# A change to a kernel

A Trainium2 kernel in raw Bass. Each change is traced through the code before it is run; then its result is given, and at the end why.

## The inputs

From the reference program:

~~~python
kernel_name = 'mk_gnn_ffn_d2_gnn_r8_d0b781'
~~~

The reference program's inputs, by name, type and shape:

~~~text
x: float32 [2500, 256]
src: int32 [80000]
dst: int32 [80000]
edge_type_8: int32 [80000]
L0_gnn_basis: float32 [4, 256, 256]
L0_gnn_comp: float32 [8, 4]
L0_gnn_loop_weight: float32 [256, 256]
L0_gnn_bias_param: float32 [256]
L0_ffn_attention_mask: float32 [8, 1, 1, 512]
L0_ffn_wr: float32 [256, 1]
L0_ffn_br: float32 [1]
L0_ffn_w1: float32 [256, 1024]
L0_ffn_b1: float32 [1024]
L0_ffn_w2: float32 [1024, 256]
L0_ffn_b2: float32 [256]
L1_gnn_g0: float32 [256]
L1_gnn_b0: float32 [256]
L1_gnn_W1a: float32 [256, 256]
L1_gnn_b1a: float32 [256]
L1_gnn_g1: float32 [256]
L1_gnn_bt1: float32 [256]
L1_gnn_W1b: float32 [256, 256]
L1_gnn_b1b: float32 [256]
L1_gnn_W2a: float32 [256, 256]
L1_gnn_b2a: float32 [256]
L1_gnn_g2: float32 [256]
L1_gnn_bt2: float32 [256]
L1_gnn_W2b: float32 [256, 256]
L1_gnn_b2b: float32 [256]
L1_ffn_sW1: float32 [256, 256]
L1_ffn_sb1: float32 [256]
L1_ffn_sW2: float32 [256, 128]
L1_ffn_sb2: float32 [128]
L1_ffn_sW3: float32 [128, 256]
L1_ffn_sb3: float32 [256]
L1_ffn_eW1: float32 [4, 256, 128]
L1_ffn_eb1: float32 [4, 128]
L1_ffn_eW2: float32 [4, 128, 64]
L1_ffn_eb2: float32 [4, 64]
L1_ffn_eW3: float32 [4, 64, 256]
L1_ffn_eb3: float32 [4, 256]
L1_ffn_gW: float32 [256, 4]
L1_ffn_gb: float32 [4]
~~~

## The kernel

This version passes the check below. Parts that the changes do not touch are left out, as marked.

~~~python
from contextlib import ExitStack
import concourse.bass as bass
from concourse import mybir
F32 = mybir.dt.float32
BF16 = mybir.dt.bfloat16
I32 = mybir.dt.int32
U16 = mybir.dt.uint16
ALU = mybir.AluOpType
ACT = mybir.ActivationFunctionType
AX = mybir.AxisListType.X
P = 128
N = 2500
D = 256
KD = D // P
E = 80000
TP = 125
NT = N // TP
TG = 4
G = NT // TG
GN = TP * TG
CH = E // P
CJ = CH // TP
U = 4
PRE = U
PAD = PRE + CH + 3 * U
R = 8
NB = 4
H = 1024
HM = H // P
KEEP = 1249
EPS = 1e-5
NE = 4
EH1, EH2 = 128, 64
FAR = 4096.0
PARTS = 3
EXACT = 254.0
AB_ACT, AB_DVE = (0, 2, 4), (1, 3)
AB = 5
TB = 8
M3 = ((7, 5, 6), (2, 3, 4))
BLOCKS = [(0, 8), (8, 16), (16, 20)]
class Count:
    def __init__(self, sem):
        self.sem, self.base, self.k, self.reg, self.per = sem, 0, 0, None, 0
    def step(self, ins):
        ins.then_inc(self.sem, 1)
        self.k += 1
        return self.at(self.k)
    def at(self, k):
        return self.base + k if self.reg is None else self.reg * self.per + (self.base + k)
    def enter(self, reg, per):
        self.base, self.k, self.reg, self.per = self.base + self.k, 0, reg, per
    def leave(self, trips):
        assert self.k == self.per, (self.k, self.per)
        self.base, self.k, self.reg = self.base + trips * self.per, 0, None
def gnn_ffn_kernel(nc, a, out, h_table, x_table):
    with ExitStack() as ctx:
        def sb(name, shape, dt=F32):
            return ctx.enter_context(nc.sbuf_tensor(name, shape, dt))
        def sem(name):
            return ctx.enter_context(nc.semaphore(name))
        bank = [ctx.enter_context(nc.psum_tensor(f"bank{i}", [P, 512], F32)) for i in range(8)]
        bank16 = [b[:, :].bitcast(BF16) for b in bank]
        class Area:
            def __init__(self, name, words):
                self.t, self.words, self.n = sb(name, [P, words]), words, 0
            def take(self, words, parts=P, dt=None):
                v = self.t[0:parts, self.n:self.n + words]
                self.n += words
                assert self.n <= self.words, (self.n, self.words)
                return v if dt is None else v.bitcast(dt)
            def anew(self, at=0):
                self.n = at
                return self
        NH = N // 2
        X = sb("X", [TP, NT, D])
# ... lines 77 to 80 left out
        ident = sb("ident", [P, P])
        ident16 = sb("ident16", [P, P], BF16)
        ones = sb("ones", [P, P])
# ... lines 84 to 88 left out
        tile_lo = sb("tile_lo", [NT, 1])
        tile_hi = sb("tile_hi", [NT, 1])
        earlier = sb("earlier", [TP, TG * NE * NE])
        src_of = sb("src_of", [P, PAD], I32)
        dst_of = sb("dst_of", [P, PAD])
        rng = sb("rng", [1, 3 * NT], I32)
# ... lines 95 to 108 left out
        comp_bc = sb("comp_bc", [P, R * NB])
# ... lines 110 to 112 left out
        cmax = sb("cmax", [TP, 2, CJ])
        lohi = sb("lohi", [NT, 2])
# ... lines 115 to 123 left out
        W0 = adj.take(KD * (R + 1) * D).rearrange("p (k n) -> p k n", k=KD)
        basis = adj.take(NB * KD * D).rearrange("p (b k o) -> p b k o", b=NB, k=KD)
        hst = adj.take(2 * R * D, TP).rearrange("p (u n) -> p u n", u=2)
        pT0 = adj.take(KD * GN).rearrange("p (k n) -> p k n", k=KD)
        edge_i = adj.take(3 * CJ * P, TP, I32).rearrange("p (a n) -> p a n", a=3)
        edge_f = adj.take(3 * CJ * P, TP).rearrange("p (a n) -> p a n", a=3)
        spread = adj.take(2 * CH, TP).rearrange("p (a n) -> p a n", a=2)
        near = adj.take(CH, NT)
        chunk_no = adj.take(CH, NT)
        bias_row = adj.take(D, 1)
        lo_row = adj.take(2 * NT, 1)
# ... lines 135 to 142 left out
        hrow_of = mid.take(PAD, P, I32)
        agg = low.anew().take(NT * D, TP).rearrange("p (t d) -> p t d", t=NT)
        AT = adj.anew().take(NT * NH, TP, BF16).rearrange("p (t n) -> p t n", t=NT)
        at_flat = adj.anew().take(NT * NH, TP, BF16)
        XT = rows.anew().take(KD * N).rearrange("p (k n) -> p k n", k=KD)
        mid.anew()
        WB = mid.take(N)
# ... lines 150 to 158 left out
        Y = rows.anew().take(NT * D, TP).rearrange("p (t d) -> p t d", t=NT)
        Ys = mid.anew().take(PARTS * NT * D // 2, TP, BF16).rearrange("p (t s d) -> p t s d", s=PARTS, t=NT)
        ZT = mid.anew(mid.words - KD * N).take(KD * N).rearrange("p (g k n) -> p g k n", g=G, k=KD)
# ... lines 162 to 186 left out
        sb3_row, gb_row = adj.take(D, 1), adj.take(NE, 1)
        small = adj.take(8 * TG * NE, TP).rearrange("p (i n) -> p i n", i=8)
        pair = adj.take(2 * TG * NE * NE, TP).rearrange("p (i n) -> p i n", i=2)
        ld_edges, ld_x, ld_w0 = sem("ld_edges"), sem("ld_x"), sem("ld_w0")
        ld_small, ld_ffn, ld_gin, ld_moe = sem("ld_small"), sem("ld_ffn"), sem("ld_gin"), sem("ld_moe")
        consts = sem("consts")
        dve_order = sem("dve_order")
        dve_passed, sp_passed, pool_passed = sem("dve_passed"), sem("sp_passed"), sem("pool_passed")
        edges_f, edges_t, edges_ev = sem("edges_f"), sem("edges_t"), sem("edges_ev")
        spread_ok, spread_bc, lohi_ok, lohi_t, rng_ok = (sem(n) for n in (
            "spread_ok", "spread_bc", "lohi_ok", "lohi_t", "rng_ok"))
        ln_var, ln_rstd, ln_nrm, ln_t, ln_ev, ln_kept = (sem(n) for n in (
            "ln_var", "ln_rstd", "ln_nrm", "ln_t", "ln_ev", "ln_kept"))
        w0_ok, h_mm, h_act, h_dve, hst_free, h_stored, table_ok = (sem(n) for n in (
            "w0_ok", "h_mm", "h_act", "h_dve", "hst_free", "h_stored", "table_ok"))
        hst_dma = [sem(f"hst_dma{i}") for i in range(2)]
        used, hot, slot_ok = sem("used"), sem("hot"), sem("slot_ok")
# ... lines 204 to 220 left out
        LN = {"stage0": 0, "stage1": 1, "stage2": 2, "stage3": 3}
        @block.sync
        def _(sp):
            def node_dma(dst, src, lo, hi, s):
                sp.dma_start(dst(0, lo), src(0, lo)).then_inc(s, 16)
                sp.dma_start(dst(lo, hi), src(lo, hi)).then_inc(s, 16)
            for i, name in enumerate(("src", "edge_type_8", "dst")):
                v = a[name].rearrange("(p n) -> p n", p=TP)
                node_dma(lambda l, h: edge_i[l:h, i, :], lambda l, h: v[l:h, :], 112, TP, ld_edges)
            xv = a["x"].rearrange("(t p) d -> p t d", p=TP)
            node_dma(lambda l, h: X[l:h, :, :], lambda l, h: xv[l:h, :, :], 112, TP, ld_x)
            sp.dma_start(basis, a["L0_gnn_basis"].rearrange("b (k p) o -> p b k o", p=P)).then_inc(ld_w0, 16)
            sp.dma_start(W0[:, :, R * D:(R + 1) * D],
                         a["L0_gnn_loop_weight"].rearrange("(k p) o -> p k o", p=P)).then_inc(ld_w0, 16)
            sp.dma_start(comp_bc[:, :], a["L0_gnn_comp"].rearrange("r b -> (r b)").partition_broadcast(P)).then_inc(ld_w0, 16)
            sp.dma_start(bias_row, a["L0_gnn_bias_param"].unsqueeze(0)).then_inc(ld_w0, 16)
            hv = h_table.rearrange("(t p r) o -> t p (r o)", p=TP, r=R)
            with sp.Fori(0, NT // 2) as g:
                for u in range(2):
# ... lines 240 to 243 left out
                    for lo, hi in ((0, 112), (112, TP)):
                        sp.dma_start(hv[bass.ds(g * 2 + u, 1), lo:hi, :].rearrange("a p n -> (a p) n"),
                                     hst[lo:hi, u, :]).then_inc(hst_dma[u], 16)
                    sp.wait_ge(hst_dma[u], g * 32 + 32)
                    sp.sem_inc(hst_free, 1)
# ... lines 249 to 251 left out
            sp.dma_start(w2, a["L0_ffn_w2"].rearrange("(k p) n -> p k n", p=P)).then_inc(ld_ffn, 16)
            sp.dma_start(b2_row, a["L0_ffn_b2"].unsqueeze(0)).then_inc(ld_ffn, 16)
            sp.wait_ge(f2e, 4 + NT)
            for i, name in enumerate(("L1_gnn_W1a", "L1_gnn_W1b", "L1_gnn_W2a", "L1_gnn_W2b")):
# ... lines 256 to 318 left out
            def col(dst, name, **kw):
                pool.dma_start(dst, a[name].rearrange("(m p) -> p m", **kw)).then_inc(ld_small, 16)
# ... lines 321 to 330 left out
            def ln_root(g, ln):
                pool.wait_ge(ln_var, g + (ln * G + 1))
                pool.tensor_tensor(rstd[:, bass.ds(g * TG, TG)], veps[:, :], half[0:TP, 0:TG], ALU.pow).then_inc(ln_rstd, 1)
# ... lines 334 to 385 left out
        def _(dve):
            order = Count(dve_order)
            def link(ins):
                dve.wait_ge(dve_order, order.step(ins))
            dve.wait_ge(ld_edges, 96)
            order.step(nc.vector.tensor_copy(edge_f[:, 0, :], edge_i[:, 0, :]))
            order.step(nc.vector.tensor_copy(edge_f[:, 1, :], edge_i[:, 1, :]))
            link(nc.vector.tensor_copy(edge_f[:, 2, :], edge_i[:, 2, :]))
            nc.vector.scalar_tensor_tensor(out=edge_f[:, 1, :], in0=edge_f[:, 0, :], scalar=float(R),
                                           in1=edge_f[:, 1, :], op0=ALU.mult, op1=ALU.add).then_inc(edges_f, 1)
            targets = edge_f[:, 2, :].rearrange("p (j e) -> p j e", j=CJ)
            order.step(nc.vector.tensor_reduce(cmax[:, 0, :], targets, AX, ALU.max))
            link(nc.vector.tensor_reduce(cmax[:, 1, :], targets, AX, ALU.min))
            dve.wait_ge(consts, 17)
            order.step(nc.vector.tensor_copy(ident16[:, :], ident[:, :]))
            for i in range(2):
                nc.vector.tensor_tensor(
                    spread[:, i, :].rearrange("p (q j) -> p q j", j=CJ),
                    ident[0:TP, 0:TP].unsqueeze(2).to_broadcast([TP, TP, CJ]),
                    cmax[:, i, :].unsqueeze(1).to_broadcast([TP, TP, CJ]), ALU.mult).then_inc(spread_ok, 1)
            for i, dst in enumerate((src_of, hrow_of, dst_of)):
                dve.wait_ge(edges_t, i + 1)
                v = dst[:, PRE:PRE + CH].rearrange("p (q j) -> p j q", j=CJ)
                nc.vector.tensor_copy(v[:, 0:4, :], bank[2 * i][:, 0:4 * TP].rearrange("p (j q) -> p j q", j=4)).then_inc(edges_ev, 1)
                nc.vector.tensor_copy(v[:, 4, :], bank[2 * i + 1][:, 0:TP]).then_inc(edges_ev, 1)
            for i, (limit, op, far, red) in enumerate(((tile_lo, ALU.is_lt, FAR, ALU.min), (tile_hi, ALU.is_ge, -FAR, ALU.max))):
                dve.wait_ge(spread_bc, i + 1)
                for b, lo, hi in ((0, 0, 512), (1, 512, CH)):
                    src = bank[(6, 0)[i] + b][0:NT, 0:hi - lo]
                    link(nc.vector.tensor_scalar(near[:, lo:hi], src, limit[:, :], far, op, ALU.mult))
                link(nc.vector.tensor_tensor(near[:, 0:CH], near[:, 0:CH], chunk_no, ALU.add))
                link(nc.vector.tensor_reduce(lohi[:, i:i + 1], near[:, 0:CH], AX, red))
            link(nc.vector.tensor_scalar(lohi[:, 0:1], lohi[:, 0:1], float(CH - 1), None, ALU.min))
            link(nc.vector.tensor_tensor(lohi[:, 1:2], lohi[:, 1:2], lohi[:, 0:1], ALU.max))
            link(nc.vector.tensor_scalar(lohi[:, 1:2], lohi[:, 1:2], 1.0, None, ALU.add))
            nc.vector.scalar_tensor_tensor(out=lohi[:, 1:2], in0=lohi[:, 0:1], scalar=float(2 * U + 1), in1=lohi[:, 1:2],
                                           op0=ALU.add, op1=ALU.max).then_inc(lohi_ok, 1)
            dve.wait_ge(lohi_t, 1)
            dve.wait_ge(edges_ev, 6)
            link(nc.vector.tensor_copy(lo_row, bank[2][0:1, 0:2 * NT]))
            firsts, ends, skips = (rng[:, i * NT:(i + 1) * NT] for i in range(3))
            link(nc.vector.tensor_tensor(skips, lo_row[:, 0:NT], lo_row[:, NT:2 * NT], ALU.subtract))
            link(nc.vector.tensor_scalar(skips, skips, U - 1, None, ALU.bitwise_and))
            order.step(nc.vector.tensor_scalar(ends, lo_row[:, NT:2 * NT], float(PRE), None, ALU.add))
            link(nc.vector.tensor_scalar(firsts, lo_row[:, 0:NT], float(PRE), None, ALU.add))
            nc.vector.tensor_tensor(firsts, firsts, skips, ALU.subtract).then_inc(rng_ok, 1)
            dve.wait_ge(ld_w0, 64)
            for b in range(NB):
                for r in range(R):
                    w = W0[:, :, r * D:(r + 1) * D]
                    c = comp_bc[:, r * NB + b:r * NB + b + 1]
                    if b == 0:
                        order.step(nc.vector.tensor_scalar(w, basis[:, b, :, :], c, None, ALU.mult))
                    else:
                        dve.wait_ge(dve_order, order.at(order.k - R + 1))
                        order.step(nc.vector.scalar_tensor_tensor(out=w, in0=basis[:, b, :, :], scalar=c, in1=w,
                                                                  op0=ALU.mult, op1=ALU.add))
            dve.wait_ge(dve_order, order.at(order.k))
            dve.sem_inc(w0_ok, 1)
            def mean_of(g, j):
                return means[:, bass.ds(g * TG + j, 1)]
            def layernorm(g, ln):
                for j in range(TG):
                    s = order.step(nc.vector.bn_stats(stats[:, j, :], X[:, bass.ds(g * TG + j, 1), :].rearrange("p a d -> p (a d)")))
                dve.wait_ge(dve_order, s)
                dve.sem_inc(dve_passed, 1)
                for j in range(TG):
                    s = order.step(nc.vector.bn_aggr(mv[:, j, :], stats[:, j, :]))
                dve.wait_ge(dve_order, s)
                nc.vector.tensor_scalar(veps[:, :], mv[:, :, 1], EPS, None, ALU.add).then_inc(ln_var, 1)
                link(nc.vector.tensor_copy(means[:, bass.ds(g * TG, TG)], mv[:, :, 0]))
                dve.wait_ge(ln_rstd, g + (ln * G + 1))
                dve.wait_ge(ln_t, g + (ln * G + 1))
                if ln == 1:
                    dve.wait_ge(ln_kept, g + 1)
                for j in range(TG):
                    nc.vector.tensor_scalar(nrm[:, j, :], X[:, bass.ds(g * TG + j, 1), :].rearrange("p a d -> p (a d)"),
                                            mean_of(g, j), rstd[:, bass.ds(g * TG + j, 1)], ALU.subtract, ALU.mult).then_inc(ln_nrm, 1)
            dve.wait_ge(ld_x, 32)
            LN_STEPS = 2 * TG + 1
            with dve.Fori(0, G) as g:
                order.enter(g, LN_STEPS)
                layernorm(g, 0)
                for j in range(TG):
                    dve.wait_ge(hst_free, g * TG + (j + 1))
                    for b in (2, 3):
                        dve.wait_ge(h_mm, g * (5 * TG) + (5 * j + b + 1))
                        nc.vector.tensor_copy(hst[:, j % 2, b * 512:(b + 1) * 512], bank[2 + b][0:TP, :]).then_inc(h_dve, 1)
                    dve.wait_ge(h_mm, g * (5 * TG) + (5 * j + 5))
                    xt = X[:, bass.ds(g * TG + j, 1), :].rearrange("p a d -> p (a d)")
                    nc.vector.tensor_tensor(xt, xt, bank[6][0:TP, 0:D], ALU.add).then_inc(h_dve, 1)
            order.leave(G)
            made = dve.alloc_register("made")
            dve.reg_mov(made, 0)
            dve.wait_ge(rng_ok, 1)
            def hots(t, col, offset, rows_of=None):
                n = dve.snap(made, min_val=0, max_val=NT * PAD)
                for u in range(U):
# ... lines 484 to 486 left out
                    dve.wait_ge(used, n + (u + 1))
                    nc.vector.tensor_copy(slot[:, u:u + 1], hrow_of[:, bass.ds(c, 1)]).then_inc(slot_ok, 1)
                    targets = node_no[:, bass.ds(t * TP, P)]
                    nc.vector.tensor_scalar(hot16[:, u, :], targets, dst_of[:, bass.ds(c, 1)], None, ALU.is_equal).then_inc(hot, 1)
                    nc.vector.tensor_scalar(hot_src[:, u, :], node_no[:, 0:N], src_of[:, bass.ds(c, 1)], None, ALU.is_equal).then_inc(hot, 1)
                    nc.vector.tensor_scalar(onehot[:, u, :], targets, dst_of[:, bass.ds(c, 1)], None, ALU.is_equal).then_inc(hot, 1)
                dve.reg_add(made, made, U)
            def read_rows(t):
                dve.wait_ge(tile_sum, t + 1)
                dve.wait_ge(at_t, t * len(BLOCKS) + 1)
                dve.wait_ge(over_ok, t + 1)
                for i in AB_DVE:
                    nc.vector.tensor_copy(abf[:, i * GN:(i + 1) * GN], bank[1 + i][0:TP, 0:GN]).then_inc(a_dve, 1)
            def hot_tile(t, before):
                first = dve.value_load(rng[0:1, bass.ds(t, 1)], min_val=1, max_val=PRE + CH - 1)
                end = dve.value_load(rng[0:1, bass.ds(t + NT, 1)], min_val=PRE + 1, max_val=PRE + CH + 2 * U)
                hots(t, first, U - 1, t - 1 if before else None)
                with dve.Fori(first + U, end, U) as c:
                    hots(t, c, 0)
# ... lines 506 to 559 left out
            def first_ffn(g):
                for j in range(TG):
                    dve.wait_ge(f2, g * TG + (2 * (j // 2) + 2))
                    xt = X[:, bass.ds(g * TG + j, 1), :].rearrange("p a d -> p (a d)")
                    s = order.step(nc.vector.scalar_tensor_tensor(
                        out=xt, in0=bank[4 + j // 2][0:TP, j % 2 * D:(j % 2 + 1) * D],
                        scalar=gate_w[:, bass.ds(g * TG + j, 1)], in1=xt, op0=ALU.mult, op1=ALU.add))
                dve.wait_ge(dve_order, s)
                dve.sem_inc(f2e, TG)
                layernorm(g, 2)
            def bn_group(g):
                dve.wait_ge(ln_t, g + (2 * G + 2))
                for k in range(KD):
                    nc.vector.bn_stats(bn_st[:, k, bass.ds(g, 1), :].rearrange("p a s -> p (a s)"),
                                       bank[k][:, 0:GN]).then_inc(ln_ev, 1)
# ... lines 575 to 581 left out
            def bn_affine(i_gamma, i_beta, times):
                for k in range(KD):
                    s = order.step(nc.vector.bn_aggr(bn_mv[:, k, :], bn_st[:, k, :, :].rearrange("p g s -> p (g s)")))
                dve.wait_ge(dve_order, s)
                nc.vector.tensor_scalar(bn_ve[:, :], bn_mv[:, :, 1], EPS, None, ALU.add).then_inc(bn_ve_ok, 1)
                dve.wait_ge(bn_rs_ok, times)
                link(nc.vector.tensor_tensor(bn_sc[:, :], bn_rs[:, :], gin_col[:, i_gamma, :], ALU.mult))
                link(nc.vector.tensor_tensor(bn_ms[:, :], bn_mv[:, :, 0], bn_sc[:, :], ALU.mult))
                link(nc.vector.tensor_tensor(bn_bi[:, :], gin_col[:, i_beta, :], bn_ms[:, :], ALU.subtract))
# ... lines 591 to 598 left out
            def split(g, layer):
                n = 2 * G * layer
                ts = bass.ds(g * TG, TG)
                dve.wait_ge(split_a, g * 2 + (n + 1))
                nc.vector.tensor_tensor(res, Y[:, ts, :], Ys[:, ts, 0, :], ALU.subtract).then_inc(split_d, 1)
                dve.wait_ge(split_d, g * 2 + (n + 1))
                dve.wait_ge(split_a, g * 2 + (n + 2))
                nc.vector.tensor_tensor(Ys[:, ts, 2, :], res, Ys[:, ts, 1, :], ALU.subtract).then_inc(split_d, 1)
# ... lines 607 to 667 left out
            def v3(i):
                return small[:, i, :].rearrange("p (t e) -> p t e", t=TG)
            def over_e(col):
                return col.unsqueeze(2).to_broadcast([TP, TG, NE])
# ... lines 672 to 718 left out
        def _(act):
            def ln_copy(g, ln, dst):
                act.wait_ge(ln_t, g + (ln * G + 2))
                for k in range(KD):
                    nc.scalar.activation(dst(k), bank[k][:, 0:GN], ACT.Copy).then_inc(ln_ev, 1)
            with act.Fori(0, G) as g:
                ln_copy(g, 0, lambda k: pT0[:, k, :])
                for j in range(TG):
                    act.wait_ge(hst_free, g * TG + (j + 1))
                    for b in (0, 1):
                        act.wait_ge(h_mm, g * (5 * TG) + (5 * j + b + 1))
                        nc.scalar.activation(hst[:, j % 2, b * 512:(b + 1) * 512], bank[2 + b][0:TP, :], ACT.Copy).then_inc(h_act, 1)
            act.wait_ge(consts, 17)
            with act.Fori(0, NT) as t:
                act.wait_ge(tile_sum, t + 1)
                act.wait_ge(at_t, t * len(BLOCKS) + 1)
                act.wait_ge(over_ok, t + 1)
                for i in AB_ACT:
                    nc.scalar.activation(abf[:, i * GN:(i + 1) * GN], bank[1 + i][0:TP, 0:GN], ACT.Copy).then_inc(a_act, 1)
                    if i == 0:
                        nc.scalar.activation(agg[:, bass.ds(t, 1), :].rearrange("p a d -> p (a d)"), bank[0][0:TP, 0:D], ACT.Copy).then_inc(tile_read, 1)
                for b, (lo, hi) in enumerate(BLOCKS):
                    act.wait_ge(at_t, t * len(BLOCKS) + (b + 2))
                    nc.scalar.activation(AT[:, lo:hi, bass.ds(t * TP, TP)],
                                         bank16[6 + b % 2][0:TP, :].rearrange("p (s n) -> p s n", n=P)[:, 0:hi - lo, 0:TP],
                                         ACT.Copy).then_inc(at_ev, 1)
                act.wait_ge(a_act, t * 3 + 6)
                act.wait_ge(a_dve, t * 2 + 4)
# ... lines 747 to 761 left out
            def round_rows(g, layer):
                n = 2 * G * layer
                ts = bass.ds(g * TG, TG)
                if layer == 0:
                    act.wait_ge(y_ok, g * TG + TG)
                else:
                    act.wait_ge(c2e, g * TG + (TG + 2))
                nc.scalar.activation(Ys[:, ts, 0, :], Y[:, ts, :], ACT.Copy).then_inc(split_a, 1)
                act.wait_ge(split_d, g * 2 + (n + 1))
                nc.scalar.activation(Ys[:, ts, 1, :], res, ACT.Copy).then_inc(split_a, 1)
# ... lines 772 to 795 left out
                def activate(g):
                    for h in range(2):
                        act.wait_ge(c2, g * TG + (layer * NT + 2 * h + 2))
                        for k in range(KD):
                            half_z = ZT[:, bass.ds(g, 1), k, h * GN // 2:(h + 1) * GN // 2].rearrange("p a n -> p (a n)")
                            nc.scalar.activation(zs[:, h, k, :], half_z, ACT.Relu,
                                                 bias=bn_bi[:, k:k + 1], scale=bn_sc[:, k:k + 1]).then_inc(zs_ok, 1)
# ... lines 803 to 835 left out
        def _(pe):
# ... lines 837 to 858 left out
            pe.sem_inc(ln_t, 1)
            pe.sem_inc(ln_kept, 1)
            pe.sem_inc(wb_ok, 1)
            pe.wait_ge(consts, 17)
            pe.wait_ge(edges_f, 1)
            for i in range(3):
                for j in range(CJ):
                    dst = bank[2 * i + j // 4][:, (j % 4) * TP:(j % 4 + 1) * TP]
                    last = nc.tensor.transpose(dst, edge_f[:, i, j * P:(j + 1) * P], ident[0:TP, 0:TP])
                last.then_inc(edges_t, 1)
            for i in range(2):
                if i:
                    pe.wait_ge(edges_ev, 2)
                pe.wait_ge(spread_ok, i + 1)
                for b, lo, hi in ((0, 0, 512), (1, 512, CH)):
                    last = mm(bank[(6, 0)[i] + b][0:NT, 0:hi - lo], ones[0:TP, 0:NT], spread[:, i, lo:hi], start=True, stop=True)
                last.then_inc(spread_bc, 1)
            pe.wait_ge(lohi_ok, 1)
            pe.wait_ge(edges_ev, 3)
            for i in range(2):
                last = mm(bank[2][0:1, i * NT:(i + 1) * NT], lohi[:, i:i + 1], ident[0:NT, 0:NT], start=True, stop=True)
            last.then_inc(lohi_t, 1)
            pe.wait_ge(rng_ok, 1)
            def ln_transposes(g, ln, ev_before):
                pe.wait_ge(ln_nrm, g * TG + (ln * NT + TG))
                if ev_before is not None:
                    pe.wait_ge(ln_ev, ev_before)
                for k in range(KD):
                    for j in range(TG):
                        last = nc.tensor.transpose(bank[k][:, j * TP:(j + 1) * TP], nrm[:, j, k * P:(k + 1) * P], ident[0:TP, 0:TP])
                last.then_inc(ln_t, 1)
            pe.wait_ge(w0_ok, 1)
            with pe.Fori(0, G) as g:
                ln_transposes(g, 0, None)
                pe.wait_ge(ln_ev, g * KD + KD)
                for j in range(TG):
                    for b in range(5):
                        if b < 2:
                            pe.wait_ge(h_act, g * (2 * TG) + (2 * j + b + 1))
                        else:
                            pe.wait_ge(h_dve, g * (3 * TG) + (3 * j + b - 1))
                        w = 512 if b < 4 else D
                        for k in range(KD):
                            last = mm(bank[2 + b][0:TP, 0:w], pT0[:, k, j * TP:(j + 1) * TP], W0[:, k, b * 512:b * 512 + w],
                                      start=(k == 0), stop=(k == KD - 1 and b < 4))
                        if b == 4:
                            last = mm(bank[2 + b][0:TP, 0:w], ones[0:1, 0:TP], bias_row, start=False, stop=True)
                        last.then_inc(h_mm, 1)
            summed = pe.alloc_register("summed")
            pe.reg_mov(summed, 1)
            landed = pe.alloc_register("landed")
            pe.reg_mov(landed, 16)
            def chunk(t, u, n, l, new=False):
                pe.wait_ge(hot, (n - 1) * 3 + (3 * u + 2))
                for i in range(AB):
# ... lines 914 to 926 left out
            def counters():
                return (pe.snap(summed, min_val=1, max_val=4 * NT * PAD),
                        pe.snap(landed, min_val=16, max_val=4 * 16 * NT * PAD))
            def count_round():
                pe.reg_add(summed, summed, U)
                pe.reg_add(landed, landed, 16)
            def transpose_rows(t, banks):
                pe.wait_ge(a_act, t * 3 + 6)
                pe.wait_ge(a_dve, t * 2 + 4)
                for b in banks:
                    lo, hi = BLOCKS[b]
                    pe.wait_ge(at_ev, t * len(BLOCKS) + (b + 1))
                    for s in range(lo, hi):
                        last = nc.tensor.transpose(bank16[6 + b % 2][0:TP, (s - lo) * P:(s - lo) * P + TP],
                                                   abf[:, s * TP:(s + 1) * TP], ident16[0:TP, 0:TP])
                    last.then_inc(at_t, 1)
# ... lines 943 to 958 left out
                def whole_round():
                    n, l = counters()
                    for u in range(U):
                        chunk(t, u, n, l)
                    count_round()
# ... lines 964 to 1021 left out
                def few_round(new):
                    n = pe.snap(summed, min_val=1, max_val=4 * NT * PAD)
                    l = pe.snap(landed, min_val=16, max_val=4 * 16 * NT * PAD)
                    for u in range(U):
                        pe.wait_ge(few_made, n + u)
                        pe.wait_ge(few_landed[u], l)
                        mm(bank[0][:, 0:D], few_hot[:, u, :], few_msg[:, u, :], start=new and u == 0, stop=True,
                           skip_group_check=True).then_inc(few_used, 1)
                    pe.reg_add(summed, summed, U)
                    pe.reg_add(landed, landed, 16)
# ... lines 1032 to 1136 left out
GATE_STEPS = 15
_INS = ["x", "src", "dst", "edge_type_8", "L0_gnn_basis", "L0_gnn_comp", "L0_gnn_loop_weight", "L0_gnn_bias_param",
# ... lines 1139 to 1143 left out
def kernel(**inputs):
# ... lines 1145 to 1149 left out
    arrays, args = {}, {}
    for name in _INS:
        v = _np.ascontiguousarray(inputs[name])
        arrays[f"in_{name}"] = v
        args[name] = nc.dram_tensor(f"in_{name}", v.shape, _mybir.dt.from_np(v.dtype), kind="ExternalInput").ap()
    out = nc.dram_tensor("out_dram", (N, D), _mybir.dt.float32, kind="ExternalOutput").ap()
    h_table = nc.dram_tensor("h_table", (N * R, D), _mybir.dt.float32, kind="Internal").ap()
    x_table = nc.dram_tensor("x_table", (N, D), _mybir.dt.float32, kind="Internal").ap()
# ... lines 1158 to 1161 left out
~~~

## The check

Each version is built for the chip and then run in the instruction-level simulator with its race detector on. The run must end, and the outputs must be finite and agree with the reference within bounds. A version can fail by a data race, a semaphore race, a deadlock, NaN or inf, wrong values, a read of memory that it has not written, or a refusal by the build. The simulator fills memory that was never written with NaN and refuses most reads of bytes that still belong to an earlier tile.

## Change 1, to the kernel above

~~~diff
--- before.py
+++ after.py
@@ -32,6 +32,8 @@
 NE = 4
 EH1, EH2 = 128, 64
 FAR = 4096.0
+EDGE_BANKS = (7, 0, 7)
+SPREAD_BANKS = (((7, 0), (0, 0)), ((1, 0), (0, P)))
 PARTS = 3
 EXACT = 254.0
 AB_ACT, AB_DVE = (0, 2, 4), (1, 3)
@@ -187,7 +189,7 @@
         sb3_row, gb_row = adj.take(D, 1), adj.take(NE, 1)
         small = adj.take(8 * TG * NE, TP).rearrange("p (i n) -> p i n", i=8)
         pair = adj.take(2 * TG * NE * NE, TP).rearrange("p (i n) -> p i n", i=2)
-        ld_edges, ld_x, ld_w0 = sem("ld_edges"), sem("ld_x"), sem("ld_w0")
+        ld_edges, ld_x0, ld_x, ld_w0 = sem("ld_edges"), sem("ld_x0"), sem("ld_x"), sem("ld_w0")
         ld_small, ld_ffn, ld_gin, ld_moe = sem("ld_small"), sem("ld_ffn"), sem("ld_gin"), sem("ld_moe")
         consts = sem("consts")
         dve_order = sem("dve_order")
@@ -197,6 +199,7 @@
             "spread_ok", "spread_bc", "lohi_ok", "lohi_t", "rng_ok"))
         ln_var, ln_rstd, ln_nrm, ln_t, ln_ev, ln_kept = (sem(n) for n in (
             "ln_var", "ln_rstd", "ln_nrm", "ln_t", "ln_ev", "ln_kept"))
+        early_cols = sem("early_cols")
         w0_ok, h_mm, h_act, h_dve, hst_free, h_stored, table_ok = (sem(n) for n in (
             "w0_ok", "h_mm", "h_act", "h_dve", "hst_free", "h_stored", "table_ok"))
         hst_dma = [sem(f"hst_dma{i}") for i in range(2)]
@@ -224,16 +227,17 @@
             def node_dma(dst, src, lo, hi, s):
                 sp.dma_start(dst(0, lo), src(0, lo)).then_inc(s, 16)
                 sp.dma_start(dst(lo, hi), src(lo, hi)).then_inc(s, 16)
+            xv = a["x"].rearrange("(t p) d -> p t d", p=TP)
+            node_dma(lambda l, h: X[l:h, 0:TG, :], lambda l, h: xv[l:h, 0:TG, :], 112, TP, ld_x0)
+            sp.dma_start(comp_bc[:, :], a["L0_gnn_comp"].rearrange("r b -> (r b)").partition_broadcast(P)).then_inc(ld_w0, 16)
+            sp.dma_start(basis, a["L0_gnn_basis"].rearrange("b (k p) o -> p b k o", p=P)).then_inc(ld_w0, 16)
+            sp.dma_start(W0[:, :, R * D:(R + 1) * D],
+                         a["L0_gnn_loop_weight"].rearrange("(k p) o -> p k o", p=P)).then_inc(ld_w0, 16)
+            sp.dma_start(bias_row, a["L0_gnn_bias_param"].unsqueeze(0)).then_inc(ld_w0, 16)
+            node_dma(lambda l, h: X[l:h, TG:NT, :], lambda l, h: xv[l:h, TG:NT, :], 112, TP, ld_x)
             for i, name in enumerate(("src", "edge_type_8", "dst")):
                 v = a[name].rearrange("(p n) -> p n", p=TP)
                 node_dma(lambda l, h: edge_i[l:h, i, :], lambda l, h: v[l:h, :], 112, TP, ld_edges)
-            xv = a["x"].rearrange("(t p) d -> p t d", p=TP)
-            node_dma(lambda l, h: X[l:h, :, :], lambda l, h: xv[l:h, :, :], 112, TP, ld_x)
-            sp.dma_start(basis, a["L0_gnn_basis"].rearrange("b (k p) o -> p b k o", p=P)).then_inc(ld_w0, 16)
-            sp.dma_start(W0[:, :, R * D:(R + 1) * D],
-                         a["L0_gnn_loop_weight"].rearrange("(k p) o -> p k o", p=P)).then_inc(ld_w0, 16)
-            sp.dma_start(comp_bc[:, :], a["L0_gnn_comp"].rearrange("r b -> (r b)").partition_broadcast(P)).then_inc(ld_w0, 16)
-            sp.dma_start(bias_row, a["L0_gnn_bias_param"].unsqueeze(0)).then_inc(ld_w0, 16)
             hv = h_table.rearrange("(t p r) o -> t p (r o)", p=TP, r=R)
             with sp.Fori(0, NT // 2) as g:
                 for u in range(2):
@@ -387,61 +391,6 @@
             order = Count(dve_order)
             def link(ins):
                 dve.wait_ge(dve_order, order.step(ins))
-            dve.wait_ge(ld_edges, 96)
-            order.step(nc.vector.tensor_copy(edge_f[:, 0, :], edge_i[:, 0, :]))
-            order.step(nc.vector.tensor_copy(edge_f[:, 1, :], edge_i[:, 1, :]))
-            link(nc.vector.tensor_copy(edge_f[:, 2, :], edge_i[:, 2, :]))
-            nc.vector.scalar_tensor_tensor(out=edge_f[:, 1, :], in0=edge_f[:, 0, :], scalar=float(R),
-                                           in1=edge_f[:, 1, :], op0=ALU.mult, op1=ALU.add).then_inc(edges_f, 1)
-            targets = edge_f[:, 2, :].rearrange("p (j e) -> p j e", j=CJ)
-            order.step(nc.vector.tensor_reduce(cmax[:, 0, :], targets, AX, ALU.max))
-            link(nc.vector.tensor_reduce(cmax[:, 1, :], targets, AX, ALU.min))
-            dve.wait_ge(consts, 17)
-            order.step(nc.vector.tensor_copy(ident16[:, :], ident[:, :]))
-            for i in range(2):
-                nc.vector.tensor_tensor(
-                    spread[:, i, :].rearrange("p (q j) -> p q j", j=CJ),
-                    ident[0:TP, 0:TP].unsqueeze(2).to_broadcast([TP, TP, CJ]),
-                    cmax[:, i, :].unsqueeze(1).to_broadcast([TP, TP, CJ]), ALU.mult).then_inc(spread_ok, 1)
-            for i, dst in enumerate((src_of, hrow_of, dst_of)):
-                dve.wait_ge(edges_t, i + 1)
-                v = dst[:, PRE:PRE + CH].rearrange("p (q j) -> p j q", j=CJ)
-                nc.vector.tensor_copy(v[:, 0:4, :], bank[2 * i][:, 0:4 * TP].rearrange("p (j q) -> p j q", j=4)).then_inc(edges_ev, 1)
-                nc.vector.tensor_copy(v[:, 4, :], bank[2 * i + 1][:, 0:TP]).then_inc(edges_ev, 1)
-            for i, (limit, op, far, red) in enumerate(((tile_lo, ALU.is_lt, FAR, ALU.min), (tile_hi, ALU.is_ge, -FAR, ALU.max))):
-                dve.wait_ge(spread_bc, i + 1)
-                for b, lo, hi in ((0, 0, 512), (1, 512, CH)):
-                    src = bank[(6, 0)[i] + b][0:NT, 0:hi - lo]
-                    link(nc.vector.tensor_scalar(near[:, lo:hi], src, limit[:, :], far, op, ALU.mult))
-                link(nc.vector.tensor_tensor(near[:, 0:CH], near[:, 0:CH], chunk_no, ALU.add))
-                link(nc.vector.tensor_reduce(lohi[:, i:i + 1], near[:, 0:CH], AX, red))
-            link(nc.vector.tensor_scalar(lohi[:, 0:1], lohi[:, 0:1], float(CH - 1), None, ALU.min))
-            link(nc.vector.tensor_tensor(lohi[:, 1:2], lohi[:, 1:2], lohi[:, 0:1], ALU.max))
-            link(nc.vector.tensor_scalar(lohi[:, 1:2], lohi[:, 1:2], 1.0, None, ALU.add))
-            nc.vector.scalar_tensor_tensor(out=lohi[:, 1:2], in0=lohi[:, 0:1], scalar=float(2 * U + 1), in1=lohi[:, 1:2],
-                                           op0=ALU.add, op1=ALU.max).then_inc(lohi_ok, 1)
-            dve.wait_ge(lohi_t, 1)
-            dve.wait_ge(edges_ev, 6)
-            link(nc.vector.tensor_copy(lo_row, bank[2][0:1, 0:2 * NT]))
-            firsts, ends, skips = (rng[:, i * NT:(i + 1) * NT] for i in range(3))
-            link(nc.vector.tensor_tensor(skips, lo_row[:, 0:NT], lo_row[:, NT:2 * NT], ALU.subtract))
-            link(nc.vector.tensor_scalar(skips, skips, U - 1, None, ALU.bitwise_and))
-            order.step(nc.vector.tensor_scalar(ends, lo_row[:, NT:2 * NT], float(PRE), None, ALU.add))
-            link(nc.vector.tensor_scalar(firsts, lo_row[:, 0:NT], float(PRE), None, ALU.add))
-            nc.vector.tensor_tensor(firsts, firsts, skips, ALU.subtract).then_inc(rng_ok, 1)
-            dve.wait_ge(ld_w0, 64)
-            for b in range(NB):
-                for r in range(R):
-                    w = W0[:, :, r * D:(r + 1) * D]
-                    c = comp_bc[:, r * NB + b:r * NB + b + 1]
-                    if b == 0:
-                        order.step(nc.vector.tensor_scalar(w, basis[:, b, :, :], c, None, ALU.mult))
-                    else:
-                        dve.wait_ge(dve_order, order.at(order.k - R + 1))
-                        order.step(nc.vector.scalar_tensor_tensor(out=w, in0=basis[:, b, :, :], scalar=c, in1=w,
-                                                                  op0=ALU.mult, op1=ALU.add))
-            dve.wait_ge(dve_order, order.at(order.k))
-            dve.sem_inc(w0_ok, 1)
             def mean_of(g, j):
                 return means[:, bass.ds(g * TG + j, 1)]
             def layernorm(g, ln):
@@ -461,11 +410,69 @@
                 for j in range(TG):
                     nc.vector.tensor_scalar(nrm[:, j, :], X[:, bass.ds(g * TG + j, 1), :].rearrange("p a d -> p (a d)"),
                                             mean_of(g, j), rstd[:, bass.ds(g * TG + j, 1)], ALU.subtract, ALU.mult).then_inc(ln_nrm, 1)
-            dve.wait_ge(ld_x, 32)
             LN_STEPS = 2 * TG + 1
-            with dve.Fori(0, G) as g:
-                order.enter(g, LN_STEPS)
-                layernorm(g, 0)
+            dve.wait_ge(ld_x0, 32)
+            layernorm(0, 0)
+            dve.wait_ge(ld_w0, 64)
+            for r2 in range(0, R, 2):
+                for b in range(NB):
+                    for r in (r2, r2 + 1):
+                        w = W0[:, :, r * D:(r + 1) * D]
+                        c = comp_bc[:, r * NB + b:r * NB + b + 1]
+                        if b == 0:
+                            order.step(nc.vector.tensor_scalar(w, basis[:, b, :, :], c, None, ALU.mult))
+                        else:
+                            dve.wait_ge(dve_order, order.at(order.k - 1))
+                            order.step(nc.vector.scalar_tensor_tensor(out=w, in0=basis[:, b, :, :], scalar=c, in1=w,
+                                                                      op0=ALU.mult, op1=ALU.add))
+                dve.wait_ge(dve_order, order.at(order.k))
+                dve.sem_inc(w0_ok, 1)
+            def prepare_edges():
+                dve.wait_ge(ld_edges, 96)
+                order.step(nc.vector.tensor_copy(edge_f[:, 0, :], edge_i[:, 0, :]))
+                order.step(nc.vector.tensor_copy(edge_f[:, 1, :], edge_i[:, 1, :]))
+                link(nc.vector.tensor_copy(edge_f[:, 2, :], edge_i[:, 2, :]))
+                nc.vector.scalar_tensor_tensor(out=edge_f[:, 1, :], in0=edge_f[:, 0, :], scalar=float(R),
+                                               in1=edge_f[:, 1, :], op0=ALU.mult, op1=ALU.add).then_inc(edges_f, 1)
+                targets = edge_f[:, 2, :].rearrange("p (j e) -> p j e", j=CJ)
+                order.step(nc.vector.tensor_reduce(cmax[:, 0, :], targets, AX, ALU.max))
+                link(nc.vector.tensor_reduce(cmax[:, 1, :], targets, AX, ALU.min))
+                dve.wait_ge(consts, 17)
+                order.step(nc.vector.tensor_copy(ident16[:, :], ident[:, :]))
+                for i in range(2):
+                    nc.vector.tensor_tensor(
+                        spread[:, i, :].rearrange("p (q j) -> p q j", j=CJ),
+                        ident[0:TP, 0:TP].unsqueeze(2).to_broadcast([TP, TP, CJ]),
+                        cmax[:, i, :].unsqueeze(1).to_broadcast([TP, TP, CJ]), ALU.mult).then_inc(spread_ok, 1)
+            def edge_columns(i):
+                dve.wait_ge(edges_t, max(i + 1, 2))
+                dst = (src_of, hrow_of, dst_of)[i]
+                v = dst[:, PRE:PRE + CH].rearrange("p (q j) -> p j q", j=CJ)
+                nc.vector.tensor_copy(v[:, 0:4, :], bank[EDGE_BANKS[i]][:, 0:4 * TP].rearrange("p (j q) -> p j q", j=4)).then_inc(edges_ev, 1)
+                nc.vector.tensor_copy(v[:, 4, :], bank[1][:, i * TP:(i + 1) * TP]).then_inc(edges_ev, 1)
+            def chunk_limits():
+                for i, (limit, op, far, red) in enumerate(((tile_lo, ALU.is_lt, FAR, ALU.min), (tile_hi, ALU.is_ge, -FAR, ALU.max))):
+                    dve.wait_ge(spread_bc, 1)
+                    for (b, at), lo, hi in zip(SPREAD_BANKS[i], (0, 512), (512, CH)):
+                        src = bank[b][0:NT, at:at + hi - lo]
+                        link(nc.vector.tensor_scalar(near[:, lo:hi], src, limit[:, :], far, op, ALU.mult))
+                    link(nc.vector.tensor_tensor(near[:, 0:CH], near[:, 0:CH], chunk_no, ALU.add))
+                    link(nc.vector.tensor_reduce(lohi[:, i:i + 1], near[:, 0:CH], AX, red))
+                link(nc.vector.tensor_scalar(lohi[:, 0:1], lohi[:, 0:1], float(CH - 1), None, ALU.min))
+                link(nc.vector.tensor_tensor(lohi[:, 1:2], lohi[:, 1:2], lohi[:, 0:1], ALU.max))
+                link(nc.vector.tensor_scalar(lohi[:, 1:2], lohi[:, 1:2], 1.0, None, ALU.add))
+                nc.vector.scalar_tensor_tensor(out=lohi[:, 1:2], in0=lohi[:, 0:1], scalar=float(2 * U + 1), in1=lohi[:, 1:2],
+                                               op0=ALU.add, op1=ALU.max).then_inc(lohi_ok, 1)
+            def ranges():
+                dve.wait_ge(lohi_t, 1)
+                link(nc.vector.tensor_copy(lo_row, bank[0][0:1, 0:2 * NT]))
+                firsts, ends, skips = (rng[:, i * NT:(i + 1) * NT] for i in range(3))
+                link(nc.vector.tensor_tensor(skips, lo_row[:, 0:NT], lo_row[:, NT:2 * NT], ALU.subtract))
+                link(nc.vector.tensor_scalar(skips, skips, U - 1, None, ALU.bitwise_and))
+                order.step(nc.vector.tensor_scalar(ends, lo_row[:, NT:2 * NT], float(PRE), None, ALU.add))
+                link(nc.vector.tensor_scalar(firsts, lo_row[:, 0:NT], float(PRE), None, ALU.add))
+                nc.vector.tensor_tensor(firsts, firsts, skips, ALU.subtract).then_inc(rng_ok, 1)
+            def stage0(g, more, after=()):
                 for j in range(TG):
                     dve.wait_ge(hst_free, g * TG + (j + 1))
                     for b in (2, 3):
@@ -474,7 +481,19 @@
                     dve.wait_ge(h_mm, g * (5 * TG) + (5 * j + 5))
                     xt = X[:, bass.ds(g * TG + j, 1), :].rearrange("p a d -> p (a d)")
                     nc.vector.tensor_tensor(xt, xt, bank[6][0:TP, 0:D], ALU.add).then_inc(h_dve, 1)
-            order.leave(G)
+                    if j == 0 and more:
+                        layernorm(g + 1, 0)
+                    for at, step, *args in after:
+                        if at == j:
+                            step(*args)
+            dve.wait_ge(ld_x, 32)
+            stage0(0, True, ((1, prepare_edges),))
+            stage0(1, True, ((0, edge_columns, 0), (0, edge_columns, 1), (1, edge_columns, 2)))
+            with dve.Fori(2, G - 1) as g:
+                order.enter(g - 2, LN_STEPS)
+                stage0(g, True)
+            order.leave(G - 3)
+            stage0(G - 1, False, ((0, chunk_limits), (2, ranges)))
             made = dve.alloc_register("made")
             dve.reg_mov(made, 0)
             dve.wait_ge(rng_ok, 1)
@@ -721,13 +740,30 @@
                 act.wait_ge(ln_t, g + (ln * G + 2))
                 for k in range(KD):
                     nc.scalar.activation(dst(k), bank[k][:, 0:GN], ACT.Copy).then_inc(ln_ev, 1)
-            with act.Fori(0, G) as g:
-                ln_copy(g, 0, lambda k: pT0[:, k, :])
+            EARLY = (TG - 1) * TP
+            def keep_early(g):
+                act.wait_ge(ln_t, g + 2)
+                for k in range(KD):
+                    nc.scalar.activation(pT0[:, k, 0:EARLY], bank[k][:, 0:EARLY], ACT.Copy).then_inc(early_cols, 1)
+            def keep_late(g):
+                for k in range(KD):
+                    nc.scalar.activation(pT0[:, k, EARLY:GN], bank[k][:, EARLY:GN], ACT.Copy).then_inc(ln_ev, 1)
+            keep_early(0)
+            keep_late(0)
+            def stage0(g, more):
                 for j in range(TG):
+                    if j == TG - 1 and more:
+                        keep_early(g + 1)
                     act.wait_ge(hst_free, g * TG + (j + 1))
                     for b in (0, 1):
                         act.wait_ge(h_mm, g * (5 * TG) + (5 * j + b + 1))
                         nc.scalar.activation(hst[:, j % 2, b * 512:(b + 1) * 512], bank[2 + b][0:TP, :], ACT.Copy).then_inc(h_act, 1)
+                if more:
+                    act.wait_ge(h_mm, g * (5 * TG) + 5 * TG)
+                    keep_late(g + 1)
+            with act.Fori(0, G - 1) as g:
+                stage0(g, True)
+            stage0(G - 1, False)
             act.wait_ge(consts, 17)
             with act.Fori(0, NT) as t:
                 act.wait_ge(tile_sum, t + 1)
@@ -859,26 +895,6 @@
             pe.sem_inc(ln_t, 1)
             pe.sem_inc(ln_kept, 1)
             pe.sem_inc(wb_ok, 1)
-            pe.wait_ge(consts, 17)
-            pe.wait_ge(edges_f, 1)
-            for i in range(3):
-                for j in range(CJ):
-                    dst = bank[2 * i + j // 4][:, (j % 4) * TP:(j % 4 + 1) * TP]
-                    last = nc.tensor.transpose(dst, edge_f[:, i, j * P:(j + 1) * P], ident[0:TP, 0:TP])
-                last.then_inc(edges_t, 1)
-            for i in range(2):
-                if i:
-                    pe.wait_ge(edges_ev, 2)
-                pe.wait_ge(spread_ok, i + 1)
-                for b, lo, hi in ((0, 0, 512), (1, 512, CH)):
-                    last = mm(bank[(6, 0)[i] + b][0:NT, 0:hi - lo], ones[0:TP, 0:NT], spread[:, i, lo:hi], start=True, stop=True)
-                last.then_inc(spread_bc, 1)
-            pe.wait_ge(lohi_ok, 1)
-            pe.wait_ge(edges_ev, 3)
-            for i in range(2):
-                last = mm(bank[2][0:1, i * NT:(i + 1) * NT], lohi[:, i:i + 1], ident[0:NT, 0:NT], start=True, stop=True)
-            last.then_inc(lohi_t, 1)
-            pe.wait_ge(rng_ok, 1)
             def ln_transposes(g, ln, ev_before):
                 pe.wait_ge(ln_nrm, g * TG + (ln * NT + TG))
                 if ev_before is not None:
@@ -887,23 +903,60 @@
                     for j in range(TG):
                         last = nc.tensor.transpose(bank[k][:, j * TP:(j + 1) * TP], nrm[:, j, k * P:(k + 1) * P], ident[0:TP, 0:TP])
                 last.then_inc(ln_t, 1)
-            pe.wait_ge(w0_ok, 1)
-            with pe.Fori(0, G) as g:
-                ln_transposes(g, 0, None)
-                pe.wait_ge(ln_ev, g * KD + KD)
+            def edge_columns(i):
+                pe.wait_ge(edges_f, 1)
+                pe.wait_ge(ln_ev, 2 * KD)
+                if i == 2:
+                    pe.wait_ge(edges_ev, 4)
+                for j in range(CJ):
+                    dst = bank[EDGE_BANKS[i]][:, j * TP:(j + 1) * TP] if j < CJ - 1 else bank[1][:, i * TP:(i + 1) * TP]
+                    last = nc.tensor.transpose(dst, edge_f[:, i, j * P:(j + 1) * P], ident[0:TP, 0:TP])
+                last.then_inc(edges_t, 1)
+            def spread_limits():
+                pe.wait_ge(edges_ev, 6)
+                pe.wait_ge(ln_ev, G * KD)
+                pe.wait_ge(spread_ok, 2)
+                for i in range(2):
+                    for (b, at), lo, hi in zip(SPREAD_BANKS[i], (0, 512), (512, CH)):
+                        last = mm(bank[b][0:NT, at:at + hi - lo], ones[0:TP, 0:NT], spread[:, i, lo:hi], start=True, stop=True)
+                last.then_inc(spread_bc, 1)
+            def limits_to_row():
+                pe.wait_ge(lohi_ok, 1)
+                for i in range(2):
+                    last = mm(bank[0][0:1, i * NT:(i + 1) * NT], lohi[:, i:i + 1], ident[0:NT, 0:NT], start=True, stop=True)
+                last.then_inc(lohi_t, 1)
+            def stage0(g, more, after=()):
+                pe.wait_ge(early_cols, g * KD + KD)
                 for j in range(TG):
+                    if j == TG - 1:
+                        pe.wait_ge(ln_ev, g * KD + KD)
+                        if more:
+                            ln_transposes(g + 1, 0, None)
                     for b in range(5):
                         if b < 2:
                             pe.wait_ge(h_act, g * (2 * TG) + (2 * j + b + 1))
                         else:
                             pe.wait_ge(h_dve, g * (3 * TG) + (3 * j + b - 1))
+                        pe.wait_ge(w0_ok, min(b + 1, 4))
                         w = 512 if b < 4 else D
                         for k in range(KD):
-                            last = mm(bank[2 + b][0:TP, 0:w], pT0[:, k, j * TP:(j + 1) * TP], W0[:, k, b * 512:b * 512 + w],
+                            rows_t = pT0[:, k, j * TP:(j + 1) * TP]
+                            last = mm(bank[2 + b][0:TP, 0:w], rows_t, W0[:, k, b * 512:b * 512 + w],
                                       start=(k == 0), stop=(k == KD - 1 and b < 4))
                         if b == 4:
                             last = mm(bank[2 + b][0:TP, 0:w], ones[0:1, 0:TP], bias_row, start=False, stop=True)
                         last.then_inc(h_mm, 1)
+                    for at, step, *args in after:
+                        if at == j:
+                            step(*args)
+            pe.wait_ge(consts, 17)
+            ln_transposes(0, 0, None)
+            stage0(0, True)
+            stage0(1, True, ((0, edge_columns, 0), (0, edge_columns, 1), (1, edge_columns, 2), (1, pe.wait_ge, edges_ev, 6)))
+            with pe.Fori(2, G - 1) as g:
+                stage0(g, True)
+            stage0(G - 1, False, ((0, spread_limits), (2, limits_to_row)))
+            pe.wait_ge(rng_ok, 1)
             summed = pe.alloc_register("summed")
             pe.reg_mov(summed, 1)
             landed = pe.alloc_register("landed")
~~~

### Trace

1. Hunks in order.
- Constants: `EDGE_BANKS = (7, 0, 7)`, `SPREAD_BANKS` (banks 7, 0, 1, 0).
- New semaphores `ld_x0`, `early_cols`.
- SP: X split into tiles 0:4 (`ld_x0`, 32) and 4:20 (`ld_x`, 32); `ld_w0` loads next; edges last.
- DVE: edge work and W0 build removed from the top.
- DVE: `layernorm(0, 0)` first; W0 built in relation pairs, `w0_ok` counts to 4; edge work as functions; `stage0` with `layernorm(g + 1, 0)` after j = 0.
- DVE: g = 0, 1 unrolled, loop 2..3, g = 4 unrolled.
- ACT: `pT0` copy split into `keep_early` (columns 0:375) and `keep_late` (375:500).
- PE: edge block removed, with its waits on `consts`, `edges_f`, `edges_ev`, `spread_ok`, `lohi_ok`, `rng_ok`.
- PE: the same work inside `stage0`, transposes of g + 1 at j = 3.

2. Start values. The lines that first increment `h_act`, `h_dve`, `hst_free` and ln_root's caller are left out. `pe.sem_inc(ln_t, 1)` is printed, so `ln_t` is g + 2 after the transposes of group g. PE at g = 0, j = 0 waits `h_act >= b + 1` (1, 2) and `h_dve >= b - 1` (1, 2, 3) before any copy exists, so these start at 2 and 3.

3. DVE start. `ld_x0 >= 32` covers both DMAs of tiles 0:4. `layernorm(0, 0)` waits `ln_t >= 1`, given at PE start. `layernorm(1, 0)` reads tiles 4..7 after `dve.wait_ge(ld_x, 32)`. `ld_w0 >= 64` is the full four DMAs. Closed.

4. W0 order. In a pair, steps run r2, r2+1 per b. Before step k+1 the wait is `order.at(order.k - 1)`, step k−1, the previous write of the same `w`. The counter only passes k−1 once k−1 steps have completed on a queue the Trainium skill (PSUM — Partial Sum Buffer) states is strict FIFO. PE bank b reads W0 columns b·512.., relations 2b and 2b+1, under `w0_ok >= b + 1`; b = 4 (loop weight, `bias_row`) waits 4, behind `ld_w0`. The pairs match.

5. Order counter. `layernorm` takes 4 + 4 + 1 = 9 steps = `LN_STEPS`. The loop runs g = 2, 3: `G - 3` = 2 trips, register `g - 2`. `stage0` adds no step. Consistent.

6. `nrm` reuse. `layernorm(g+1)` writes `nrm` after `ln_t >= g + 2`, the transposes of g done. PE's transposes of g+1 wait `ln_nrm >= 4(g+1) + 4`. DVE runs it after tile (g, 0), PE needs it at (g, 3): no cycle. `dve_passed` and `ln_var` keep their totals and order.

7. Early write of `pT0`. `keep_early(g+1)` waits `ln_t >= g + 3`, incremented by the last transpose, issued after the matmuls of j = 0..2 that read columns 0:375. The Trainium skill (TensorE: Matmul & The Clock Gate) states matmuls start and end in program order, so those reads are over. Meanwhile j = 3 reads 375:500, disjoint. `keep_late(g+1)` overwrites those only after `h_mm >= 20g + 20`. PE reads early columns under `early_cols >= 2g + 2`, late ones under `ln_ev >= 2g + 2`.

8. Banks 0, 1 overwritten by transposes of g+1: guarded by `pe.wait_ge(ln_ev, g * KD + KD)`, i.e. `keep_late(g)` finished, with `keep_early(g)` earlier and already awaited. Cycle test at g = 0: ACT at j = 3 waits `ln_t >= 3`; PE needs `ln_ev >= 2` (given at start) and `ln_nrm >= 8`. PE then waits `h_act >= 7`, = 2 + 5 copies, from j = 2, issued before `keep_early`. Free of deadlock.

9. Edge columns, PE after (1, 0). It waits `ln_ev >= 4`: `keep_late(1)` follows `h_mm >= 20`, reachable; banks 0, 1 then hold nothing unread. `edges_f` comes from DVE after tile (0, 1). i = 0 writes bank 7 and bank 1 [0:125]; i = 1 writes bank 0 and bank 1 [125:250]. DVE waits `edges_t >= 2` for both, so it does not read bank 1 while PE writes it. i = 2 waits `edges_ev >= 4`, which DVE gives after its tile (1, 0) and `layernorm(2, 0)` (needs `ln_t >= 3`, already met). It writes bank 7 and bank 1 [250:375]; DVE waits `edges_t >= 3`. PE then waits `edges_ev >= 6`, before the transposes of group 2 at (1, 3) take banks 0, 1. DVE's tile (1, 1) needs `h_mm >= 30`, issued before PE's wait, and `hst_free >= 6`, which rests on tile 3's store. No cycle. ACT touches banks 0, 1 again only under `ln_t >= 4`.

10. Transposes sharing bank 1 do not accumulate; each overwrites its columns and data of the others stays. The same holds for the two `start=True` matmuls into bank 0 at [0:113] and [128:241]: the PSUM page above says the first-matmul flag clears bits, not data. Widths: 512 and 625 − 512 = 113, each inside a bank.

11. Spread, PE after (4, 0). Waits `ln_ev >= 10`: `keep_late(4)` ends ACT's trip g = 3, after `h_mm >= 80`. Banks 0, 1 free; bank 7 free by `edges_ev >= 6`. One `spread_bc` increment on the last of four matmuls; DVE waits 1 for both i. DVE reads i = 0 from bank 7 and bank 0 at 0, i = 1 from bank 1 and bank 0 at 128, as written. PE's j = 1, 2 use banks 2..6 only.

12. `limits_to_row` waits `lohi_ok`, incremented after every linked read of bank 0, then writes bank 0 [0:40]. DVE `ranges` after (4, 2) waits `lohi_t`. PE at (4, 2) needs `h_dve` from tile (4, 1), which DVE reaches after `chunk_limits`, whose `spread_bc` is earlier. PE waits `rng_ok` before reusing bank 0. The dropped `dve.wait_ge(edges_ev, 6)` ordered DVE's writes of `src_of`, `hrow_of`, `dst_of` before `hots`; the chain `edges_ev >= 6` on PE, `spread_bc`, DVE replaces it.

13. Constants. `half` on Pool, `ones`, `ident`: PE waits `consts >= 17` before its first transpose, DVE before `ident16`; `tile_lo`, `chunk_no` are read after that wait. `ident16` is written ahead of many links and `rng_ok`.

14. SBUF aliasing. `W0`, `basis`, `hst`, `pT0`, `edge_i`, `edge_f`, `spread`, `near`, `lo_row` are successive `adj.take` slices, so disjoint though now live together. `AT` reuses `adj` later; the last new accesses end at `rng_ok`. Readers of `rng` on Pool, and parts of the bodies of chunk, tile and hots, are left out. Final totals hold: `ln_ev` 10, `ln_t` 6, `h_mm` 100, `ld_x` 32. A hidden wait `w0_ok >= 1` or `ld_x` is not visible. Two more semaphores stay below the 256 on the core, of which some are reserved.

15. Weighing. No printed access lacks an order and no cycle appeared. The riskiest new access is `keep_early(g + 1)` writing `pT0[:, k, 0:375]` while group g still multiplies; `act.wait_ge(ln_t, g + 2)` closes it through PE's in-order completion. Next is bank 1 shared by edge columns and group 2's transposes, closed by the `edges_ev >= 6` wait. The forecast is a pass, with residual risk of a race report at `pT0`.

Verdict before the run: it passes the check (chance of passing: 70 in 100).

### Result

The version passed the check.

## Why change 1 passed

A near version failed with a data race:

~~~text
PsumBankConflict: PSUM bank conflict (core 0): PE WRITE(bank1) and the earlier DVE READ(bank1) both use PSUM bank 1, partitions 0-31, and nothing orders them: the earlier instruction is DVE instruction #102 and engine PE is only synchronized with DVE instructions through #100.
Prior Instruction I-768 : DVE TensorCopy out=[dt.int32@mid_set+4300:[[7680, 128], [5, 125]]] in=[dt.float32@bank1_set+125:[[512, 128], [1, 125]]]  update:S[edges_ev]++1
[cut]
~~~

From that version to this one:

~~~diff
--- before.py
+++ after.py
@@ -908,5 +908,5 @@
                 pe.wait_ge(ln_ev, 2 * KD)
                 if i == 2:
-                    pe.wait_ge(edges_ev, 2)
+                    pe.wait_ge(edges_ev, 4)
                 for j in range(CJ):
                     dst = bank[EDGE_BANKS[i]][:, j * TP:(j + 1) * TP] if j < CJ - 1 else bank[1][:, i * TP:(i + 1) * TP]
~~~

The tightest place is PSUM bank 1, which holds the fifth column block of all three edge arrays at `i * TP`. DVE's `edge_columns` makes two copies per i, each incrementing `edges_ev`. The counts are 1 (bank 7) and 2 (bank 1 at 0) for i = 0, then 3 (bank 0) and 4 (bank 1 at 125) for i = 1.

PE's `edge_columns(2)` writes bank 7 and bank 1 [250:375]. `pe.wait_ge(edges_ev, 4)` holds it until all four reads have finished.

The near version waited for 2, which frees bank 7 and covers only the first bank 1 read. The message names the uncovered read, I-768, `bank1_set+125`, DVE #102, with PE synchronized only through #100. The gap of two instructions matches counts 3 and 4. The message is cut before it shows the PE write. Between the wait for 2 and the wait for `edges_ev >= 6`, the only PE write to bank 1 in the code is the last transpose of i = 2.

The columns are disjoint. The rule, from the Trainium skill (PSUM — Partial Sum Buffer), is that two engines must be ordered by bank and quadrant, not by address. The message agrees.

Before the change each block had its own bank, `bank[2 * i + 1]`, so this wait was not needed. The pass is a simulator result; a chip was not run.

The trace in hindsight. The forecast was right. Step 9 decided it: it saw that bank 1 is shared and closed i = 0, 1 with `edges_t >= 2` and i = 2 with `edges_ev >= 4`. It did not count the four increments to show why 2 is too few. Step 15 ranked `pT0` first and tied bank 1 only to `edges_ev >= 6`, passing over the wait that the near version lacked.

No step that bears on the verdict is found false. Step 1 is loose on the SP order: the `ld_w0` loads are issued between the two X loads, not after both.

Step 2 inferred the start values of `h_act` and `h_dve`, which are set in left-out lines. Step 9's `hst_free >= 6` and steps 13 and 14 also rested on left-out lines. The run settles the `pT0` doubt for the checker only.

To carry over. When a change packs several PE outputs into one PSUM bank at different columns, number every evacuating copy's increment. Check that each later PE write waits for the count of the last earlier read of that bank, or for a signal that covers it, not just the last read of its own columns.
